# A change to a kernel

A Trainium2 kernel in raw Bass. Each change is traced through the code before it is run; then its result is given, and at the end why.

## The inputs

From the reference program:

~~~python
kernel_name = 'mk_decoder_preln_d2_seqx_r8_9c5384'
~~~

The reference program's inputs, by name, type and shape:

~~~text
x: float32 [16, 56, 256]
ctx_1024: float32 [16, 1500, 128]
L0_attn_Wq: float32 [256, 256]
L0_attn_bq: float32 [256]
L0_attn_Wk: float32 [256, 256]
L0_attn_bk: float32 [256]
L0_attn_Wv: float32 [256, 256]
L0_attn_bv: float32 [256]
L0_attn_Wo: float32 [256, 256]
L0_attn_bo: float32 [256]
L0_attn_alibi_slopes: float32 [16]
L0_xattn_Wq: float32 [256, 2048]
L0_xattn_Wk: float32 [128, 2048]
L0_xattn_Wv: float32 [128, 2048]
L0_xattn_Wo: float32 [2048, 256]
L0_xattn_gq: float32 [128]
L0_xattn_gk: float32 [128]
L0_ffn_factors: float32 [8, 256, 256]
L0_ffn_bias: float32 [256]
L1_attn_W_Q: float32 [256, 256]
L1_attn_W_K: float32 [128, 256]
L1_attn_W_V: float32 [128, 256]
L1_attn_W_O: float32 [256, 256]
L1_xattn_Wq: float32 [256, 256]
L1_xattn_bq: float32 [256]
L1_xattn_Wk: float32 [128, 256]
L1_xattn_bk: float32 [256]
L1_xattn_Wv: float32 [128, 256]
L1_xattn_bv: float32 [256]
L1_xattn_Wkv_dca: float32 [128, 512]
L1_xattn_bkv_dca: float32 [512]
L1_xattn_qn_w: float32 [16]
L1_xattn_qn_b: float32 [16]
L1_xattn_kn_w: float32 [16]
L1_xattn_kn_b: float32 [16]
L1_xattn_kn_dca_w: float32 [16]
L1_xattn_kn_dca_b: float32 [16]
L1_xattn_Wo: float32 [256, 256]
L1_xattn_bo: float32 [256]
L1_ffn_gate_w: float32 [16, 256]
L1_ffn_w1: float32 [16, 64, 256]
L1_ffn_w2: float32 [16, 256, 64]
L1_ffn_w3: float32 [16, 64, 256]
L1_ffn_ws_gate: float32 [256, 256]
L1_ffn_ws_up: float32 [256, 256]
L1_ffn_ws_down: float32 [256, 256]
L1_ffn_shared_gate_w: float32 [1, 256]
~~~

## The kernel

This version passes the check below. Parts that the changes do not touch are left out, as marked.

~~~python
from contextlib import ExitStack
import numpy as np
import concourse.bass as bass
from concourse import mybir
from concourse.alu_op_type import AluOpType as ALU
ACT = mybir.ActivationFunctionType
AX = mybir.AxisListType
F32 = mybir.dt.float32
F32R = mybir.dt.float32r
U32 = mybir.dt.uint32
P = 128
B, S, D = 16, 56, 256
R = 2 * S
# ... lines 14 to 17 left out
HM = 8
KC = D // P
W = HM * S
C = 1500
CD = 128
CR = 125
# ... lines 24 to 31 left out
ACC = [8, 0, 0] + [8] * (CT - 3)
# ... lines 33 to 35 left out
LAG, LESS, EXP, PV = 3, 1, 2, 3
# ... lines 37 to 43 left out
class Step:
    def __init__(self, sem, n=1):
        self.sem, self.n = sem, n
    def credit(self, eng):
        eng.sem_inc(self.sem, CREDIT * self.n)
    def done(self, index):
        return (index + 1 + CREDIT) * self.n
def wait(eng, step, index):
    eng.wait_ge(step.sem, step.done(index))
# ... lines 53 to 69 left out
def build(nc, a, out):
    ctx = ExitStack()
    with ctx:
# ... lines 73 to 77 left out
        def step(name, n=1):
            s = Step(sem(name), n)
            by_engine[name.split("_")[0]].append(s)
            return s
        PS = ctx.enter_context(nc.psum_tensor("PS", [P, 8, 512], F32))
        x = sb("x", [P, NT, D])
        ident = sb("ident", [P, P])
        ones = sb("ones", [P, P])
# ... lines 86 to 200 left out
        Qall = take(B, 2, W)
        take = region(S0, SREG)
        Sall = take(CT, 2 * W)
        take = region(M0, MREG)
        Mx = take(2 * W)
        Mb = take(2 * W)
        Zs = take(2 * W)
        rz = take(2 * W)
# ... lines 209 to 220 left out
        values_at = region(M0 + 4 * W, 4 * W)(6, H, HV), region(C0 + 1024 + C, CT * CD)(5, H, HV)
# ... lines 222 to 235 left out
        mcol = sb("mcol", [P, 8])
        zcol = sb("zcol", [P, 8])
        mdiag = sb("mdiag", [P, 7, P])
        take = region(M0, MREG)
        OTs = take(G, H, R)
        flat = mdiag[:, :, :].rearrange("p a q -> p (a q)")
# ... lines 242 to 273 left out
        pe_qhT, act_qhT, pe_qt, dve_qt = step("pe_qhT"), step("act_qhT"), step("pe_qt"), step("dve_qt")
        pe_vo, act_vo = step("pe_vo"), step("act_vo")
        sp_cxT = [step(f"sp_cxT{c}", 16) for c in range(CT // CHUNK)]
        sp_cxn = [step(f"sp_cxn{c}", 16) for c in range(CT // CHUNK)]
        act_whi, dve_wlo = sem("act_whi"), sem("dve_wlo")
        act_chi, dve_clo, act_qhi, dve_qlo = step("act_chi"), step("dve_clo"), step("act_qhi"), step("dve_qlo")
        pe_kp, act_sq, dve_ss = step("pe_kp"), step("act_sq"), step("dve_ss")
        pool_vek, pool_rk = step("pool_vek"), step("pool_rk")
# ... lines 282 to 291 stand in the diff
        pe_q1, dve_qs, act_q1s, dve_q1ss = step("pe_q1"), step("dve_qs"), step("act_q1s"), step("dve_q1ss")
        pool_q1v, pool_q1r, dve_q1n, pe_q1T = step("pool_q1v"), step("pool_q1r"), step("dve_q1n"), step("pe_q1T")
        act_q1, dve_q1m, dve_kmd = step("act_q1"), step("dve_q1m", 2), step("dve_kmd", 2)
        act_yh, pe_vd, dve_vd = sem("act_yh"), sem("pe_vd"), sem("dve_vd")
        pe_k1, act_k1c, act_k1s, dve_k1ss = step("pe_k1"), step("act_k1c"), step("act_k1s"), step("dve_k1ss")
        pool_k1v, pool_k1r, dve_k1n, pe_k1T, act_k1T = (
            step("pool_k1v"), step("pool_k1r"), step("dve_k1n"), step("pe_k1T"), step("act_k1T"))
# ... lines 299 to 311 left out
        def _(sp):
# ... lines 313 to 315 left out
            for dst, name in ((ident, "ident"), (wq0, "wq0"), (wk0, "wk0"), (wv0, "wv0"), (bqk0, "bqk0")):
# ... lines 317 to 325 left out
            def context(X):
                def part(b, c):
                    span = slice(c * CHUNK * CR, (c + 1) * CHUNK * CR)
                    sp.dma_start(cxT[:, span], a["ctxT"][b, :, span]).then_inc(sp_cxT[c].sem, 16)
                def part_rows(b, c):
                    span = slice(c * CHUNK * CR, (c + 1) * CHUNK * CR)
                    sp.dma_start(cxn[0:CR, c * CHUNK:(c + 1) * CHUNK, :],
                                 a["ctx"][b, span, :].rearrange("(t r) c -> r t c", r=CR)).then_inc(sp_cxn[c].sem, 16)
# ... lines 334 to 356 left out
            wait(sp, dve_ot, B - 1)
# ... lines 358 to 372 left out
            wait(sp, dve_ot, 2 * B - 1)
# ... lines 374 to 379 left out
        def _(pe):
            for s in by_engine["pe"]:
                s.credit(pe)
            def norm_T(js, L, bank=0):
                for g, j in enumerate(js):
                    wait(pe, dve_xn, L + j)
                    wait(pe, act_xT, L + j - 1)
                    for k in range(KC):
                        ins = pe.transpose(PS[:, bank, k * R:(k + 1) * R], xn[0:R, g, k * P:(k + 1) * P],
                                           ident[0:R, 0:R])
                    ins.then_inc(pe_xT.sem, 1)
            def project(left, right, row, bank, ready=None):
                if row is not None:
                    at = slice(32 * row, 32 * row + 1)
                    pe.matmul(PS[0:R, bank, 0:D], ones[at, 0:R], rows[at, :], start=True, stop=False)
                if ready is not None:
                    wait(pe, *ready)
                for n, (le, ri) in enumerate(zip(left, right)):
                    ins = pe.matmul(PS[0:R, bank, 0:D], le, ri, start=(row is None and n == 0), stop=(n == len(left) - 1))
                ins.then_inc(pe_y.sem, 1)
            def self_scores(js, U, J, ready):
                for g, j in enumerate(js):
                    for s, n in ready:
# ... lines 403 to 405 left out
                    for b in range(2):
                        for m in range(KC):
                            ins = pe.matmul(PS[SL * b:SL * b + SL, S_BANKS[g][m], 0:W], SA.qT[:, g, m, S * b:S * b + SL],
                                            SA.Km[:, g, b, 0 if U == NT else m], start=True, stop=True)
                    ins.then_inc(pe_s.sem, 1)
            def self_values(js, wv, width):
                half = width // 2
                for g, j in enumerate(js):
                    for b in range(2):
                        for k in range(KC):
                            odd_even = wv[:, k, :].rearrange("p (a e d) -> p e a d", e=2, d=HD)
                            for e in range(2):
                                ins = pe.matmul(PS[SL * e:SL * e + S, Q_BANKS[g], b * half:(b + 1) * half],
                                                xT[:, g, k, b * S:(b + 1) * S], odd_even[:, e],
                                                start=(k == 0), stop=(k == KC - 1), skip_group_check=True)
                    ins.then_inc(pe_v.sem, 1)
            def self_probabilities_T(js, U, ready):
                for g, j in enumerate(js):
                    wait(pe, *ready(j))
# ... lines 425 to 440 left out
            def context_out(js, U, V, wout, row):
# ... lines 442 to 446 left out
                for g, j in enumerate(js):
                    project([V.cT[:, g, k] for k in range(KC)], [wout[:, k, :] for k in range(KC)], row, S_BANKS[g][0],
                            ready=(act_cT, U + j))
# ... lines 450 to 483 left out
            def value_output(pairs, wvT, wo, V):
                for n in range(H // 2):
                    wait(pe, act_vo, V + n - 2)
                    for h in range(2):
                        ins = pe.matmul(PS[:, 6 + n % 2, h * D:(h + 1) * D], wvT[0:pairs, 2 * n + h, :], wo[0:pairs, 2 * n + h, :],
                                        start=True, stop=True, skip_group_check=True)
# ... lines 490 to 499 left out
            def tile_of(t, n_rows):
                return [c[:, t * CR:t * CR + n_rows] for c in (c_hi, c_lo)]
            def keys(b, t, half):
                K = b * CT + t
                context_part(0, b, t)
                for n in (0, 1) if half == 0 else (2, 3):
                    wait(pe, act_sq, K * 4 + n - 2)
                    three_passes(PS[0:CR, n % 2, :], tile_of(t, CR), [w[:, n * 512:(n + 1) * 512] for w in (w_hi, w_lo)])\
                        .then_inc(pe_kp.sem, 1)
            def scores(b, t):
# ... lines 510 to 514 left out
                for m in range(2):
                    ins = three_passes(PS[0:CR, 2 + m, 0:W], tile_of(t, CR), (q_hi[:, m, :], q_lo[:, m, :]))
                ins.then_inc(pe_sx.sem, 1)
            def keys_1(b, t):
# ... lines 519 to 524 left out
                pe.matmul(PS[0:n_rows, bank, 0:D], ones_r[:, 0:n_rows], b_hi, start=False, stop=True, skip_group_check=True)
                pe.matmul(PS[0:n_rows, bank, 0:D], ones_r[:, 0:n_rows], b_lo, start=False, stop=True, skip_group_check=True)\
                    .then_inc(pe_k1.sem, 1)
            def keys_1T(b, t):
# ... lines 529 to 531 left out
                for m in range(KC):
                    ins = pe.transpose(PS[:, 5, m * CR:m * CR + n_rows],
                                       centred(t)[0:n_rows, m * P:(m + 1) * P], ident[0:n_rows, 0:n_rows])
                ins.then_inc(pe_k1T.sem, 1)
            def scores_1(b, t):
# ... lines 537 to 539 left out
                for m in range(2):
                    ins = pe.matmul(PS[0:n_rows, 2 + m, 0:W], keyT[:, t % 3, m, 0:n_rows], Qall[:, b, m, :],
                                    start=True, stop=True)
                ins.then_inc(pe_sx.sem, 1)
            def weighted_values(b, t, odd):
                K = (B + b) * CT + t
                n_rows = rows_in(1, t)
                if t == 0:
                    wait(pe, act_un, B + b - 1)
                wait(pe, act_v, b * CT + t)
                wait(pe, act_p, K)
                for r in range(4):
                    for j in range(4):
                        h = 4 * r + j
                        ins = pe.matmul(PS[32 * j:32 * j + HV, 4, r * S:(r + 1) * S], value_tile(odd, t)[0:n_rows, h, :],
                                        Sall[0:n_rows, t, h * S:(h + 1) * S], start=(t == 0 and r == 0),
                                        stop=(t == CT - 1 and r == 3), skip_group_check=True)
                ins.then_inc(pe_pv.sem, 1)
            def sums_to_heads(b):
                wait(pe, act_un, B + b)
                wait(pe, act_mb, B + b + 1 if not isinstance(b, int) or b < B - 1 else B + b)
                wait(pe, dve_zr, b - 1)
                pe.matmul(PS[:, 6, 0:QW], zsel[:, :], un, start=True, stop=True).then_inc(pe_zs.sem, 1)
            def weighted_context(X, b, t):
# ... lines 564 to 567 left out
                if t == 0:
                    wait(pe, act_un, X * B + b - 1)
                wait(pe, act_p, K)
                for m in range(2):
                    ins = pe.matmul(PS[:, 4 + m, 0:W], cxn[0:n_rows, t, :], Sall[0:n_rows, t, m * W:(m + 1) * W],
                                    start=(t == 0), stop=(t == CT - 1))
                ins.then_inc(pe_pv.sem, 1)
            def maxima_T(u):
                wait(pe, dve_mxr, u * CT + CT - 1)
                for q in range(7):
# ... lines 578 to 589 stand in the diff
                    ins = pe.matmul(PS[:, 7, 4 * CR + q:4 * CR + q + 1], Zs[0:CR, q * P:(q + 1) * P], ones[0:CR, 0:1],
                                    start=True, stop=True, skip_group_check=True)
                ins.then_inc(pe_zc.sem, 1)
            def cross_attention(X):
                def iteration(b, stage, before, sums, odd=0):
                    u0 = X * B + b
                    for u in range(CT + LAG):
# ... lines 597 to 601 left out
                        if before and PV <= u < CT + PV:
# ... lines 603 to 608 left out
                        if u == 0 and (before or sums):
                            if X == 0:
                                wait(pe, act_rz, u0 - 3)
                            else:
                                wait(pe, dve_zr, b - 3)
                        if u == 0 and sums and X == 0:
                            sum_columns(u0 - 2)
# ... lines 616 to 622 stand in the diff
                            (scores, scores_1)[X](b, u - LAG)
# ... lines 624 to 630 stand in the diff
                iteration(1, True, True, False, 1)
                if X == 0:
                    with loop(pe, 2, B) as b:
                        iteration(b, True, True, True)
                else:
                    with loop(pe, 1, B // 2) as i:
                        iteration(2 * i, True, True, True, 0)
# ... lines 638 to 644 left out
            def tiles(i, more):
# ... lines 646 to 649 left out
                for u in range(4 * G + 3):
# ... lines 651 to 661 left out
                    if 2 <= u < 4 * G + 2:
# ... lines 663 to 665 left out
                        for h in range(4):
                            ins = pe.transpose(PS[:, 5 + n % 2, h * R:(h + 1) * R], qn_a[0:R, 4 * n + h, :],
                                               ident[0:R, 0:R])
                        ins.then_inc(pe_qhT.sem, 1)
                    if u >= 3:
# ... lines 671 to 673 left out
                        for h in range(4 * n, 4 * n + 4):
                            ins = pe.matmul(PS[:, 7, (h % 4) * R:(h % 4 + 1) * R], wkT_x0[:, h, :], qhT[:, h, :],
                                            start=True, stop=True, skip_group_check=True)
# ... lines 677 to 696 left out
            def dca_value_heads(n):
                if n >= 2:
                    pe.wait_ge(dve_vd, n - 1)
                for b in range(2):
                    ins = pe.matmul(PS[:, 5 + n % 2, b * D:(b + 1) * D], y_heads[:, 2 * n + b, :], wkv_d[:, D:2 * D],
                                    start=True, stop=True, skip_group_check=True)
# ... lines 703 to 747 left out
            for n in range(2):
# ... lines 749 to 751 left out
                for m in range(KC):
                    ins = pe.transpose(PS[:, 1, m * P:(m + 1) * P], kd[:, n, m * P:(m + 1) * P], ident[:, :])
# ... lines 754 to 793 left out
            def tiles(i, more):
                js = [i * G + g for g in range(G)]
                for g, j in enumerate(js):
# ... lines 797 to 799 left out
                    for b in range(2):
                        for m in range(KC):
                            at = m * HM * NDCA
                            ins = pe.matmul(PS[SL * b:SL * b + SL, S_BANKS[g][0], at:at + HM * NDCA],
                                            DCA.qT[:, g, m, S * b:S * b + SL], DCA.Km[:, g, b, m], start=True, stop=True,
                                            skip_group_check=True)
# ... lines 806 to 835 left out
            for j in range(NT):
                wait(pe, dve_ot, B + 2 * j + 1)
# ... lines 838 to 841 left out
            def tiles(i, more):
# ... lines 843 to 853 left out
                for g, j in enumerate(js):
                    wait(pe, dve_x, 6 * NT + i * G - 1)
                    for w, c, n in ((0, 0, 512), (0, 512, 512), (0, 1024, 256), (1, 0, 256), (1, 256, 512), (1, 768, 512)):
                        if (w, c) == (0, 0):
                            pe.wait_ge(dve_h.sem, dve_h.done(j - 1) - 2)
                        elif (w, c) == (0, 1024):
                            pe.wait_ge(dve_h.sem, dve_h.done(j - 1) - 1)
                        at = w * FA + c
                        for k in range(KC):
                            ins = pe.matmul(PS[0:R, 1 + at // 512, at % 512:at % 512 + n], xT[:, g, k],
                                            w13[:, k, w, c:c + n], start=(k == 0), stop=(k == KC - 1),
                                            skip_group_check=True)
# ... lines 866 to 893 left out
        def _(act):
# ... lines 895 to 901 left out
            def self_values(js, U, pairs):
                for g, j in enumerate(js):
                    wait(act, pe_v, U + j)
                    for e in range(2):
                        at = slice(SL * e, SL * e + S)
                        v = PS[at, Q_BANKS[g], 0:2 * pairs * HD].rearrange("p (b a d) -> p b a d", b=2, a=pairs)
                        ins = act.copy(SA.va[at, g, :, 0:pairs, e * HV:e * HV + HD], v)
# ... lines 909 to 917 left out
            def self_probabilities_T(js, U):
                for g, j in enumerate(js):
                    for n in range(2):
                        act.wait_ge(pe_pT.sem, pe_pT.done(U + j) - 1 + n)
                        act.copy(SA.PT[:, g, 4 * n:4 * n + 4, :], PS[:, S_BANKS[g][n], :].rearrange("p (h q) -> p h q", h=4))\
                           .then_inc(act_pT.sem, 1)
            def context_out(js, U, V, bias):
                for g, j in enumerate(js):
# ... lines 926 to 928 left out
                    if bias is not None:
                        act.activation(to[:, 0], c[:, 0], ACT.Identity, bias=bias[:, 0:1])
                        act.activation(to[:, 1], c[:, 1], ACT.Identity, bias=bias[:, 1:2]).then_inc(act_cT.sem, 1)
                    else:
                        act.copy(to, c).then_inc(act_cT.sem, 1)
# ... lines 934 to 940 left out
            def tiles(i, more):
                js = [i * G + g for g in range(G)]
                after = [j + G for j in js]
                self_values(js, 0, PAIRS)
                if more:
                    norm_T(after, 0)
# ... lines 947 to 949 left out
                if more:
                    queries_0(after)
# ... lines 952 to 958 left out
            def value_output(V):
                for n in range(H // 2):
                    wait(act, pe_vo, V + n)
                    act.copy(vo[:, 2 * n:2 * n + 2, :], PS[:, 6 + n % 2, :].rearrange("p (h d) -> p h d", h=2))\
                       .then_inc(act_vo.sem, 1)
            def squares(b, t, half):
                K = b * CT + t
                for n in (0, 1) if half == 0 else (2, 3):
                    wait(act, pe_kp, K * 4 + n)
                    if n in SUMMED[t]:
                        i = sum(SUMS[:t]) + SUMMED[t].index(n)
                        wait(act, dve_ss, b * sum(SUMS) + i - 2)
                        act.activation(sqr[0:CR, i % 2, :], PS[0:CR, n % 2, :], ACT.Square).then_inc(act_sq.sem, 1)
                    else:
                        wait(act, pool_vek, K - 2)
                        done = b * sum(ACC) + sum(ACC[:t]) + 4 * (n // 2)
                        for h in range(4):
                            wait(act, act_scrap, done + h - 1)
                            ins = act.activation(scrap[0:CR, :], PS[0:CR, n % 2, h * XD:(h + 1) * XD], ACT.Square,
                                                 accum_out=ssr[0:CR, t % 2, 4 * n + h:4 * n + h + 1])
                            ins.then_inc(act_scrap.sem, 1)
                        wait(act, act_scrap, done + 3)
                        act.sem_inc(act_sq.sem, 1)
            def key_squares_1(b, t, odd):
# ... lines 983 to 989 left out
                act.copy(centred(t)[0:n_rows, :], PS[0:n_rows, bank, 0:D]).then_inc(act_k1c.sem, 1)
                wait(act, pe_pv, (B + b - 2) * CT + t)
                act.copy(value_tile(odd, t)[0:n_rows, :, 1:HV],
                         PS[0:n_rows, bank, D:2 * D].rearrange("p (h d) -> p h d", h=H)).then_inc(act_v.sem, 1)
            def keys_T(b, t):
# ... lines 995 to 997 left out
                act.activation(keyT[:, t % 3, :, 0:n_rows], PS[:, 5, 0:KC * CR].rearrange("p (m r) -> p m r", m=KC)[:, :, 0:n_rows],
                               ACT.Identity, scale=lncol[:, 2:3], bias=lncol[:, 3:4]).then_inc(act_k1T.sem, 1)
            def keep_scores(b, t):
# ... lines 1001 to 1004 left out
                act.copy(Sall[0:n_rows, t, :].rearrange("p (m w) -> p m w", m=2), PS[0:n_rows, 2:4, 0:W])\
                   .then_inc(act_t.sem, 1)
            def split_context(X, b, c):
                span = slice(c * CHUNK * CR, (c + 1) * CHUNK * CR)
# ... lines 1009 to 1012 left out
                elif X == 1 and not at_first(b):
                    wait(act, pe_k1, last)
                act.copy(c_hi[:, span], cxT[:, span]).then_inc(act_chi.sem, 1)
            def split_queries(b):
                if not at_first(b):
                    wait(act, pe_sx, b * CT - 1)
                act.copy(q_hi[:, :, :], Qall[:, b]).then_inc(act_qhi.sem, 1)
# ... lines 1020 to 1022 left out
                if X == 0:
                    wait(act, pool_d, K)
                wait(act, dve_d, K)
                p = Sall[0:n_rows, t, :]
                act.activation(p, p, ACT.Exp, scale=scale).then_inc(act_p.sem, 1)
            def keep_maxima(X, b):
                u = X * B + b
                if X == 0 and not at_first(b):
# ... lines 1031 to 1043 stand in the diff
                    act.copy(Qall[:, b], PS[:, 4:6, 0:W]).then_inc(act_un.sem, 1)
                else:
                    wait(act, dve_ot, B + b - 1)
                    act.copy(un, PS[:, 4, 0:QW]).then_inc(act_un.sem, 1)
            def cross_attention(X):
                def iteration(b, stage, before, sums, ahead, odd=0):
                    for u in range(CT + LAG):
                        if stage and X == 0 and u == 2:
# ... lines 1052 to 1057 left out
                        if u == 1 and before:
                            keep_maxima(X, b - 1)
                        if X == 0 and u == EXP and before:
# ... lines 1061 to 1067 left out
                        if before and EXP + 1 - X <= u < CT + EXP:
                            probabilities(X, b - 1, u - EXP, (XD, HD)[X] ** -0.5)
                        if stage and X == 1 and u >= LAG:
                            keep_scores(b, u - LAG)
                        if u == CT + LAG - 1 and before:
                            keep_outputs(X, b - 1)
                        if u == LAG + 2 and sums and X == 0:
# ... lines 1075 to 1090 left out
            def stage_outputs(j):
                g = j % G
                if j < G:
                    wait(act, dve_ot, B - 1)
                else:
                    wait(act, pe_y, NT + 2 * ROWS_AT[j // G - 1] + g)
                act.copy(OTs[:, g, :, 0:S], Qall[:, 2 * j].rearrange("p m (h s) -> p (m h) s", h=HM)).then_inc(act_ots.sem, 1)
            act.wait_ge(sp_wx0, 8 * 16)
            act.copy(w_hi[:, :], wk_x0).then_inc(act_whi, 1)
            act.wait_ge(dve_wlo, 1)
            value_output(0)
            def tiles(i, more):
# ... lines 1103 to 1106 left out
                for u in range(4 * G + 2):
# ... lines 1108 to 1115 left out
                    if u >= 2:
# ... lines 1117 to 1119 left out
                        act.copy(qhT[:, 4 * n:4 * n + 4, :], PS[:, 5 + n % 2, 0:4 * R].rearrange("p (h r) -> p h r", h=4))\
# ... lines 1121 to 1132 left out
            act.copy(y_heads.rearrange("p b (h t) -> p b h t", h=HM),
                     ydT.rearrange("p (b t) -> p b t", b=B).unsqueeze(2).broadcast_to([P, B, HM, NDCA])).then_inc(act_yh, 1)
            act.copy(w_hi[:, D:2 * D], wv_x1)
# ... lines 1136 to 1139 left out
            act.copy(w_hi[:, 0:D], wk_x1).then_inc(act_whi, 1)
            act.wait_ge(dve_setup, 22)
            act.copy(b_hi, bk_x1[0:1, :]).then_inc(act_whi, 1)
            act.copy(ones_r, ones[0:1, :]).then_inc(act_whi, 1)
# ... lines 1144 to 1181 left out
            def tiles(i, more):
                js = [i * G + g for g in range(G)]
                after = [j + G for j in js]
# ... lines 1185 to 1228 left out
        def _(dve):
            for s in by_engine["dve"]:
                s.credit(dve)
            def norm(js, L, J):
# ... lines 1233 to 1240 left out
                for g, j in enumerate(js):
                    wait(dve, pool_rs, L + j)
                    wait(dve, pe_xT, L + j - G)
                    dve.tensor_scalar(xn[0:R, g, :], x[0:R, j, :], lnmv[0:R, g, 0:1], lnrs[0:R, g:g + 1],
                                      ALU.subtract, ALU.mult).then_inc(dve_xn.sem, 1)
            def head_sel(T):
                return hmask[:, :].unsqueeze(2).broadcast_to([P, HM, T])
            def less_largest(js, U, V, banks, largest, z):
                for g, j in enumerate(js):
# ... lines 1250 to 1254 left out
                    dve.tensor_tensor(z(g), s, top_of.unsqueeze(3).broadcast_to([P, KC, HM, V.T]), ALU.subtract)\
                       .then_inc(dve_z.sem, 1)
            def normal_context(js, U, V):
                for g, j in enumerate(js):
# ... lines 1259 to 1262 left out
                    if U == NT:
                        dve.tensor_tensor(V.cx[:, g, :].rearrange("p (h m d) -> p m h d", h=HM, m=KC),
                                          o[:, :, 0:HD].rearrange("p (m h) d -> p m h d", m=KC),
                                          V.rc[:, g, :].rearrange("p (m h) -> p m h", m=KC).unsqueeze(3)
                                          .broadcast_to([P, KC, HM, HD]), ALU.mult).then_inc(dve_cx.sem, 1)
                    else:
                        dve.tensor_tensor(V.cx[:, g, :].rearrange("p (h d) -> p h d", h=H), o[:, :, 0:HD],
                                          V.rc[:, g, :].unsqueeze(2).broadcast_to([P, H, HD]), ALU.mult)\
                           .then_inc(dve_cx.sem, 1)
            def self_banks(g):
                return PS[:, S_BANKS[g][0]:S_BANKS[g][1] + 1, 0:W]
# ... lines 1274 to 1281 left out
            dve.tensor_tensor(abias[:, :, :], rel[:, :].unsqueeze(1).broadcast_to([P, H, S]),
                              slopes[:, :].unsqueeze(2).broadcast_to([P, H, S]), ALU.mult).then_inc(dve_setup, 1)
            dve.wait_ge(dve_setup, 1)
            def masked_keys_0(js):
                for g, j in enumerate(js):
                    wait(dve, pe_k, j)
                    for b in range(2):
                        for m in range(KC):
                            kb = PS[:, K_BANKS[g], m * R + b * S:m * R + b * S + S]
                            dve.scalar_tensor_tensor(SA.Km[:, g, b, m].rearrange("p (h t) -> p h t", h=HM), kb.unsqueeze(1).broadcast_to([P, HM, S]),
                                                     bqk0[:, 1, m:m + 1], head_sel(S), ALU.add, ALU.mult)\
                               .then_inc(dve_km0.sem, 1)
            def tiles(i, more):
                js = [i * G + g for g in range(G)]
                after = [j + G for j in js]
                if more:
                    norm(after, 0, 0)
# ... lines 1299 to 1305 left out
                for g, j in enumerate(js):
                    wait(dve, act_e, j)
                    z = SA.Z[:, g, :, 0:S]
                    dve.tensor_tensor(z, z, causal[:, :].unsqueeze(1).broadcast_to([P, H, S]), ALU.mult)\
                       .then_inc(dve_p.sem, 1)
                if more:
                    masked_keys_0(after)
# ... lines 1313 to 1318 left out
            def by_head(row):
                return row.rearrange("p (m h) -> p m h", m=2).unsqueeze(3).broadcast_to([row.shape[0], 2, HM, S])
            def key_norms(b, t):
                K = b * CT + t
                wait(dve, pool_vek, K - 2)
                for i, n in enumerate(SUMMED[t]):
                    wait(dve, act_sq, K * 4 + n)
                    dve.tensor_reduce(ssr[0:CR, t % 2, 4 * n:4 * n + 4],
                                      sqr[0:CR, (sum(SUMS[:t]) + i) % 2, :].rearrange("p (h d) -> p h d", h=4), AX.X, ALU.add)\
                       .then_inc(dve_ss.sem, 1)
            def scores(b, t):
# ... lines 1330 to 1335 left out
                dve.tensor_tensor(Sall[0:CR, t, :].rearrange("p (m h s) -> p m h s", m=2, h=HM),
                                  PS[0:CR, 2:4, 0:W].rearrange("p m (h s) -> p m h s", h=HM),
                                  by_head(rkr[0:CR, t % 6, :]), ALU.mult).then_inc(dve_t.sem, 1)
            def running_maximum(X, b, t):
# ... lines 1340 to 1345 left out
                if t == 0:
                    wait(dve, pe_mT, X * B + b - 1)
                    dve.tensor_copy(Mx[0:CR, :], Sall[0:CR, 0, :]).then_inc(dve_mxr.sem, 1)
# ... lines 1349 to 1352 left out
            def sum_probabilities(X, b, t):
                K = (X * B + b) * CT + t
                n_rows = rows_in(X, t)
                wait(dve, act_p, K)
                if t == 0:
                    wait(dve, pe_zc, X * B + b - 1)
                    dve.tensor_copy(Zs[0:CR, :], Sall[0:CR, 0, :]).then_inc(dve_sum.sem, 1)
                else:
                    wait(dve, dve_sum, K - 1)
                    dve.tensor_tensor(Zs[0:n_rows, :], Zs[0:n_rows, :], Sall[0:n_rows, t, :], ALU.add)\
# ... lines 1363 to 1374 stand in the diff
                    dve.tensor_reduce(mcol[:, 4 * (bank - 6):4 * (bank - 6) + n],
                                      PS[:, bank, 0:n * CR].rearrange("p (a r) -> p a r", a=n), AX.X, ALU.max)\
                       .then_inc(dve_mcol.sem, 1)
                wait(dve, dve_mcol, u)
            def reciprocal_sums(u):
                wait(dve, pe_zc, u)
                dve.reciprocal(zcol[:, 0:7], PS[:, 7, 4 * CR:4 * CR + 7]).then_inc(dve_zcol.sem, 1)
            def outputs_1(b, odd):
# ... lines 1383 to 1385 left out
                wait(dve, act_un, B + b)
                o = Qall[:, b - odd, 0, :].rearrange("p (r z s) -> p r z s", r=4, z=2)[:, :, odd]
                dve.tensor_tensor(o, un.rearrange("p (r s) -> p r s", r=4), rzb.rearrange("p (r s) -> p r s", r=4), ALU.mult)\
                   .then_inc(dve_ot.sem, 1)
            def outputs(X, b):
                wait(dve, act_rz, X * B + b)
                wait(dve, act_un, X * B + b)
                o = Qall[:, b].rearrange("p m w -> p (m w)")
                dve.tensor_tensor(o, o, rz[:, :], ALU.mult).then_inc(dve_ot.sem, 1)
            def split_context(X, b, c):
                span = slice(c * CHUNK * CR, (c + 1) * CHUNK * CR)
# ... lines 1397 to 1408 left out
            def normal_keys(b, t):
# ... lines 1410 to 1413 left out
                dve.tensor_tensor(k, k, spread(rkr[0:n_rows, t % 6, :], n_rows, HD), ALU.mult).then_inc(dve_k1n.sem, 1)
            def less_maximum(X, b, t):
                K = (X * B + b) * CT + t
                n_rows = rows_in(X, t)
                if t == 0:
                    wait(dve, act_mb, X * B + b)
                wait(dve, dve_mxr, K)
                s = Sall[0:n_rows, t, 0:DIFF[X]]
                dve.tensor_tensor(s, s, Mb[0:n_rows, 0:DIFF[X]], ALU.subtract).then_inc(dve_d.sem, 1)
            def cross_attention(X):
                def iteration(b, stage, before, sums, ahead, odd=0):
                    u0 = X * B + b
                    for u in range(CT + LAG):
                        if stage and X == 1 and u == 0:
                            key_sums(b, 0)
                        if u == 0 and before:
# ... lines 1430 to 1440 stand in the diff
                            key_norms(b, u)
                        if stage and X == 1 and 2 <= u < CT + 2:
                            normal_keys(b, u - 2)
                        if stage and X == 1 and 1 <= u < CT:
                            key_sums(b, u)
                        for c in split_now(X, b, u, stage, ahead):
                            split_context(X, *c)
                        if before and 0 <= u - LESS < CT:
                            less_maximum(X, b - 1, u - LESS)
                        if X == 0 and before and PV <= u < CT + PV:
                            sum_probabilities(X, b - 1, u - PV)
                        if stage and X == 0 and u >= LAG:
                            scores(b, u - LAG)
                            running_maximum(X, b, u - LAG)
                        if stage and X == 1 and u > LAG:
# ... lines 1456 to 1464 stand in the diff
                            else:
                                outputs_1(b - 2, odd)
                for c in range(CT // CHUNK):
                    split_context(X, 0, c)
                iteration(0, True, False, False, True)
                iteration(1, True, True, False, True)
                if X == 0:
# ... lines 1472 to 1482 left out
            dve.tensor_scalar(wkT_x0, wkT_x0, gqk[:, 0:1], gqk[:, 1:2], ALU.mult, ALU.mult).then_inc(dve_setup, 1)
            dve.wait_ge(act_whi, 1)
            dve.tensor_tensor(w_lo[:, :], wk_x0, w_hi[:, :].bitcast(F32), ALU.subtract).then_inc(dve_wlo, 1)
            def tiles(i, more):
# ... lines 1487 to 1490 left out
                for u in range(4 * G + 3):
# ... lines 1492 to 1499 left out
                    if 1 <= u <= 4 * G:
# ... lines 1501 to 1503 left out
                        dve.tensor_tensor(qn_a[0:R, 4 * n:4 * n + 4, :], PS[0:R, 1 + n, :].rearrange("p (h d) -> p h d", h=4),
                                          rq_a[0:R, g, 4 * n:4 * n + 4].unsqueeze(2).broadcast_to([R, 4, XD]), ALU.mult)\
# ... lines 1506 to 1523 left out
            def centre(v, n, at):
# ... lines 1525 to 1528 left out
                dve.tensor_scalar(mean[:, 0:n], mean[:, 0:n], 1.0 / HD, None, ALU.mult).then_inc(dve_setup, 1)
                dve.wait_ge(dve_setup, at + 2)
                dve.tensor_tensor(v, v, mean[:, 0:n].unsqueeze(2).broadcast_to([P, n, HD]), ALU.subtract)\
                   .then_inc(dve_setup, 1)
            def dca_value_heads(n):
                dve.wait_ge(pe_vd, n + 1)
                v = dca_values[:, 2 * n:2 * n + 2].rearrange("p b m (h d) -> p (b m) h d", h=HM)
                dve.tensor_tensor(v[:, :, :, 0:HD], PS[:, 5 + n % 2, :].rearrange("p (z h d) -> p z h d", z=2 * KC, h=HM),
                                  hmask[:, :].unsqueeze(1).unsqueeze(3).broadcast_to([P, 2 * KC, HM, HD]), ALU.mult)\
# ... lines 1538 to 1544 left out
            dve.tensor_scalar(mixed, mixed, 8 ** -0.5, None, ALU.mult).then_inc(dve_setup, 1)
# ... lines 1546 to 1557 left out
            dve.tensor_copy(dca_values.rearrange("p b m (h d) -> p (b m) h d", h=HM)[:, :, :, HD],
                            hmask[:, :].unsqueeze(1).broadcast_to([P, B * KC, HM])).then_inc(dve_setup, 1)
# ... lines 1560 to 1576 left out
            for n in range(2):
                dve.wait_ge(pool_kd, 2 * n + 2)
                dve.tensor_tensor(kd[:, n, :].rearrange("p (h d) -> p h d", h=H), kd[:, n, :].rearrange("p (h d) -> p h d", h=H),
                                  spread(rs1a[:, n, :], P, HD), ALU.mult).then_inc(dve_kd, 1)
# ... lines 1581 to 1585 left out
            def rotate(js):
                for g, j in enumerate(js):
                    wait(dve, pe_q, NT + j)
                    q = PS[:, Q_BANKS[g], 0:2 * KC * R].rearrange("p (z r) -> p z r", z=2 * KC)
                    along = lambda tab: tab[:, :].unsqueeze(1).broadcast_to([P, KC, R])
                    dve.tensor_tensor(rope[:, 0], q[:, 0:KC], along(cosT), ALU.mult).then_inc(dve_rope.sem, 1)
                    dve.tensor_tensor(rope[:, 1], q[:, KC:2 * KC], along(sinT), ALU.mult).then_inc(dve_rope.sem, 1)
                    wait(dve, pe_k, NT + j)
                    dve.tensor_tensor(rope[:, 2, 0], PS[:, K_BANKS[g], 0:R], cosT[:, :], ALU.mult).then_inc(dve_rope.sem, 1)
                    dve.tensor_tensor(rope[:, 2, 1], PS[:, K_BANKS[g], R:2 * R], sinT[:, :], ALU.mult).then_inc(dve_rope.sem, 1)
# ... lines 1596 to 1599 left out
                    for b in range(2):
                        dve.tensor_tensor(SA.Km[:, g, b, 0].rearrange("p (h t) -> p h t", h=HM),
                                          rope[:, 2, 0, b * S:(b + 1) * S].unsqueeze(1).broadcast_to([P, HM, S]),
                                          head_sel(S), ALU.mult).then_inc(dve_km1.sem, 1)
# ... lines 1604 to 1614 left out
            def dca_normal_queries(js):
                for g, j in enumerate(js):
                    wait(dve, pool_q1r, j)
                    q = qs[0:R, g, :].rearrange("p (h d) -> p h d", h=H)
                    dve.tensor_tensor(q, q, spread(rs1a[0:R, g, :], R, HD), ALU.mult).then_inc(dve_q1n.sem, 1)
# ... lines 1620 to 1627 left out
            def tiles(i, more):
                js = [i * G + g for g in range(G)]
                after = [j + G for j in js]
# ... lines 1631 to 1649 left out
            def tiles(i, more):
                js = [i * G + g for g in range(G)]
                after = [j + G for j in js]
# ... lines 1653 to 1678 left out
            def tiles(i, more):
# ... lines 1680 to 1693 left out
                for g, j in enumerate(js):
# ... lines 1695 to 1703 left out
                    dve.wait_ge(dve_tw.sem, dve_tw.done(j) - 2)
                    dve.reciprocal(tw[0:R, g, 1:2], tw[0:R, g, 0:1]).then_inc(dve_tw.sem, 1)
                    dve.wait_ge(dve_tw.sem, dve_tw.done(j) - 1)
# ... lines 1707 to 1710 left out
                    for n in range(2):
                        dve.tensor_scalar(hot[0:R, g, n, :], eidx[0:R, :], topf[0:R, g, n:n + 1], tw[0:R, g, 2 + n:3 + n],
                                          ALU.is_equal, ALU.mult).then_inc(dve_hot.sem, 1)
                    wait(dve, dve_hot, j)
                    dve.tensor_tensor(comb[0:R, g, 0:E], hot[0:R, g, 0, :], hot[0:R, g, 1, :], ALU.add).then_inc(dve_comb.sem, 1)
                    dve.tensor_scalar(comb[0:R, g, E:EW], lg[0:R, g, E:E + 1].broadcast_to([R, EW - E]), 1.0, 0.25,
                                      ALU.add, ALU.mult).then_inc(dve_comb.sem, 1)
                for g, j in enumerate(js):
# ... lines 1719 to 1722 left out
                    dve.scalar_tensor_tensor(flat_h, th[0:R, g, :], 1.0, h1, ALU.add, ALU.mult).then_inc(dve_h.sem, 1)
                    dve.wait_ge(dve_h.sem, dve_h.done(j) - 2)
                    dve.tensor_tensor(flat_h, flat_h, h3, ALU.mult).then_inc(dve_h.sem, 1)
                    dve.wait_ge(dve_h.sem, dve_h.done(j) - 1)
# ... lines 1727 to 1740 left out
        def _(pool):
# ... lines 1742 to 1744 left out
            pool.memset(ones[:, :], 1.0).then_inc(pool_init, 1)
# ... lines 1746 to 1777 left out
            def less_maximum(X, b, t):
                K = (X * B + b) * CT + t
                n_rows = rows_in(X, t)
                if t == 0:
                    wait(pool, act_mb, X * B + b)
# ... lines 1783 to 1788 left out
                pool.tensor_tensor(s, s, Mb[0:n_rows, DIFF[X]:], ALU.subtract).then_inc(pool_d.sem, 1)
# ... lines 1790 to 1809 left out
            def stage_outputs(j):
                g = j % G
                if j < G:
                    wait(pool, dve_ot, B - 1)
# ... lines 1814 to 1849 left out
            for n in range(2):
                pool.wait_ge(dve_kd, 2 * n + 2)
                pool.tensor_scalar(ss1a[:, n, :], ss1a[:, n, :], 1.0 / HD, 1e-6, ALU.mult, ALU.add).then_inc(pool_kd, 1)
# ... lines 1853 to 1860 left out
            def rsqrt_rows(to, v, rows, n, ready_v, ready_r, index):
                pool.sem_inc(pool_beat, 1)
                pool.tensor_scalar(v, v, 1.0 / HD, 1e-6, ALU.mult, ALU.add).then_inc(ready_v.sem, 1)
# ... lines 1864 to 1881 left out
def layout(v):
    f = {n: np.asarray(t) for n, t in v.items()}
    def chunks(w):
# ... lines 1885 to 1939 left out
    out.update(
        ident=np.eye(P, dtype=np.float32),
# ... lines 1942 to 1961 left out
~~~

## The check

Each version is built for the chip and then run in the instruction-level simulator with its race detector on. The run must end, and the outputs must be finite and agree with the reference within bounds. A version can fail by a data race, a semaphore race, a deadlock, NaN or inf, wrong values, a read of memory that it has not written, or a refusal by the build. The simulator fills memory that was never written with NaN and refuses most reads of bytes that still belong to an earlier tile.

## Change 1, to the kernel above

~~~diff
--- before.py
+++ after.py
@@ -282,10 +282,9 @@
         pe_sx, dve_t, dve_mxr = step("pe_sx"), step("dve_t"), step("dve_mxr")
         pool_d, dve_d, act_p, dve_sum, pe_pv = (
             step("pool_d"), step("dve_d"), step("act_p"), step("dve_sum"), step("pe_pv"))
-        pe_mT, dve_mcol, dve_diag, pe_mb, act_mb = (
-            step("pe_mT"), step("dve_mcol", 2), step("dve_diag", 2), step("pe_mb", 2), step("act_mb", 2))
-        pe_zc, dve_zcol, dve_zdiag, pe_zb, act_rz, act_un, dve_ot = (
-            step("pe_zc"), step("dve_zcol"), step("dve_zdiag", 2), step("pe_zb", 2), step("act_rz"), step("act_un"), step("dve_ot"))
+        pe_mT, dve_mcol, pe_mb, act_mb = step("pe_mT"), step("dve_mcol", 2), step("pe_mb", 2), step("act_mb", 2)
+        pe_zc, dve_zcol, pe_zb, act_rz, act_un, dve_ot = (
+            step("pe_zc"), step("dve_zcol"), step("pe_zb", 2), step("act_rz"), step("act_un"), step("dve_ot"))
         act_ots, pool_ots = step("act_ots"), step("pool_ots")
         sp_wx1, pe_kd, dve_kd, act_kd, pool_kd, pe_kdT = (
             sem("sp_wx1"), sem("pe_kd"), sem("dve_kd"), sem("act_kd"), sem("pool_kd"), sem("pe_kdT"))
@@ -578,12 +577,16 @@
                     ins = pe.transpose(PS[:, 6 + q // 4, (q % 4) * CR:(q % 4 + 1) * CR], Mx[0:CR, q * P:(q + 1) * P],
                                        ident[0:CR, 0:CR])
                 ins.then_inc(pe_mT.sem, 1)
-            def to_all_partitions(ready, u, done):
-                for m in range(2):
-                    pe.wait_ge(ready.sem, ready.done(u) - 1 + m)
-                    pe.matmul(PS[:, 6 + m, 0:W], ones[:, :],
-                              mdiag[:, :, :].rearrange("p a q -> p (a q)")[:, m * W:(m + 1) * W], start=True, stop=True)\
-                        .then_inc(done.sem, 1)
+            def to_all_partitions(col, done):
+                for m, chunks in enumerate((range(0, 4), range(4, 7))):
+                    if col is mcol:
+                        pe.wait_ge(dve_mcol.sem, dve_mcol.done(done[1]) - 1 + m)
+                    elif m == 0:
+                        wait(pe, dve_zcol, done[1])
+                    for q in chunks:
+                        ins = pe.matmul(PS[:, 6 + m, q % 4 * P:(q % 4 + 1) * P], col[:, q:q + 1].broadcast_to([P, P]), ident[:, :],
+                                        start=True, stop=True, skip_group_check=True)
+                    ins.then_inc(done[0].sem, 1)
             def sum_columns(u):
                 wait(pe, dve_sum, u * CT + CT - 1)
                 for q in range(7):
@@ -616,7 +619,7 @@
                         if u == 0 and before:
                             maxima_T(u0 - 1)
                         if u == 1 and before:
-                            to_all_partitions(dve_diag, u0 - 1, pe_mb)
+                            to_all_partitions(mcol, (pe_mb, u0 - 1))
                         if stage and X == 0 and u < CT:
                             keys(b, u, 1)
                         if u >= LAG and stage:
@@ -624,7 +627,7 @@
                         if u == LAG + 2 and sums and X == 0:
                             if before:
                                 wait(pe, act_mb, u0 - 1)
-                            to_all_partitions(dve_zdiag, u0 - 2, pe_zb)
+                            to_all_partitions(zcol, (pe_zb, u0 - 2))
                         if u == LAG + 2 and sums and X == 1:
                             sums_to_heads(b - 2)
                 iteration(0, True, False, False, 0)
@@ -1031,13 +1034,13 @@
                     wait(act, pool_d, u * CT - 1)
                 if X == 1 or not at_first(b):
                     wait(act, dve_d, u * CT - 1)
-                for m in range(2):
+                for m, n in enumerate((512, 2 * W - 512)):
                     act.wait_ge(pe_mb.sem, pe_mb.done(u) - 1 + m)
-                    act.copy(Mb[0:CR, m * W:(m + 1) * W], PS[0:CR, 6 + m, 0:W]).then_inc(act_mb.sem, 1)
+                    act.copy(Mb[0:CR, m * 512:m * 512 + n], PS[0:CR, 6 + m, 0:n]).then_inc(act_mb.sem, 1)
             def keep_sums(u):
                 wait(act, pe_zb, u)
                 wait(act, dve_ot, u - 1)
-                act.copy(rz[:, :].rearrange("p (m w) -> p m w", m=2), PS[:, 6:8, 0:W]).then_inc(act_rz.sem, 1)
+                act.copy(rz[:, :], PS[:, 6:8, :].rearrange("p a n -> p (a n)")[:, 0:2 * W]).then_inc(act_rz.sem, 1)
             def keep_outputs(X, b):
                 wait(act, pe_pv, (X * B + b) * CT + CT - 1)
                 if X == 0:
@@ -1363,12 +1366,6 @@
                        .then_inc(dve_sum.sem, 1)
             def spread(v, rows, T):
                 return v.unsqueeze(2).broadcast_to([rows, H, T])
-            def diagonal(col, after, n, done):
-                wait(dve, after, n)
-                for q in (slice(0, 4), slice(4, 7)):
-                    size = q.stop - q.start
-                    dve.tensor_tensor(mdiag[:, q, :], ident[:, :].unsqueeze(1).broadcast_to([P, size, P]),
-                                      col[:, q].unsqueeze(2).broadcast_to([P, size, P]), ALU.mult).then_inc(done.sem, 1)
             def maxima(u):
                 wait(dve, pe_mT, u)
                 for bank, n in ((6, 4), (7, 3)):
@@ -1430,11 +1427,6 @@
                             maxima(u0 - 1)
                         if u == 0 and sums and X == 0:
                             reciprocal_sums(u0 - 2)
-                        if u == 0 and before:
-                            if X == 0:
-                                diagonal(mcol, pe_zb, u0 - 3, dve_diag)
-                            else:
-                                diagonal(mcol, pe_mb, u0 - 2, dve_diag)
                         if stage and X == 0 and u == 2:
                             split_queries(b)
                         if stage and X == 0 and u < CT:
@@ -1456,9 +1448,6 @@
                             running_maximum(X, b, u - LAG - 1)
                         if stage and X == 1 and u == CT + LAG - 1:
                             running_maximum(X, b, u - LAG)
-                        if u == LAG + 1 and sums and X == 0:
-                            wait(dve, dve_zcol, u0 - 2)
-                            diagonal(zcol, pe_mb, u0 - 1 if before else u0 - 2, dve_zdiag)
                         if u == LAG + 3 and sums:
                             if X == 0:
                                 outputs(X, b - 2)
~~~

### Trace

1. Hunks, in diff order.
 - Steps: `dve_diag` and `dve_zdiag` are dropped. `pe_mT`, `dve_mcol`(2), `pe_mb`(2), `act_mb`(2), `pe_zc`, `dve_zcol`, `pe_zb`(2) stay.
 - PE `to_all_partitions`: the stationary operand becomes a broadcast column of `mcol` or `zcol`, the moving one `ident`. Four matmuls go to bank 6 and three to bank 7, 128 columns each. It waits on `dve_mcol` or `dve_zcol`.
 - Two PE call sites, at u == 1 and u == LAG + 2.
 - ACT `keep_maxima` and `keep_sums`: the split 448 + 448 becomes 512 + 384.
 - DVE: `diagonal` is removed, with its calls at u == 0 and u == LAG + 1 and their waits on `pe_zb`, `pe_mb`, `dve_zcol`.

2. Is the arithmetic the same? Before, out[p, 128q + j] = sum over k of 1 * ident[k, j] * col[k, q] = col[j, q]. Now lhsT[k, p] = col[k, q] and rhs = ident[k, j], so out[p, j] = col[j, q]. `maxima` writes `mcol[:, 0:4]` and `mcol[:, 4:7]` on all 128 partitions, and `zcol[:, 0:7]` comes from 128 partitions too. Column 7 is never read. The values agree.

3. Shapes. S = 56 and W = 448, so 2W = 896 = 7 * 128. Bank 6 gets q = 0..3, columns 0..511; bank 7 gets q = 4..6, columns 0..383. `Mb[0:CR, 0:512]` takes 512 columns and `Mb[0:CR, 512:896]` takes n = 896 - 512 = 384. For `rz`, banks 6 and 7 flatten to 1024 contiguous columns and 0:896 covers all seven chunks. Each matmul writes 128 fp32 columns inside one bank. Every matmul is its own group with start and stop, and `first_mm` clears bits, not data, so a later chunk does not lose an earlier one.

4. Is the zero-step stationary operand legal? Partition step is one row; the free dim has step 0 and count 128. The Trainium skill asks only that dim 0 carry the partitions, and it allows column steps that include 0 even for fast weight load, which fp32 does not use. Nothing printed points to a refusal.

5. `mcol` read after write. `dve_mcol` has n = 2: `done(u) - 1` is met by the bank 6 reduce and `done(u)` by the bank 7 reduce. Both increments are on the producing DVE instructions, and DVE is strict FIFO. Chunks 0..3 need only `mcol[:, 0:4]`, and chunks 4..6 come after m = 1. Ordered.

6. `mcol` overwrite by the next `maxima`. In the preceding iteration DVE runs `less_maximum` with `wait(dve, act_mb, X * B + b)` at t == 0. ACT's copies waited `pe_mb.done(u) - 1 + m`, which follows the matmuls that read `mcol`. That chain puts the next write after the old read.

7. `zcol`. PE's `wait(pe, dve_zcol, done[1])` follows the reciprocal that writes it. Before the next reciprocal, DVE runs `outputs`, with `wait(dve, act_rz, X * B + b)`; ACT's `keep_sums` waited `pe_zb`. The overwrite is ordered as well.

8. Waits that left with `diagonal`. `pe_zb` u0 - 3 and `pe_mb` u0 - 2 protected `mdiag`, which this stage no longer writes. But `diagonal` also stood at a position on DVE: the removed block at u == 0 came after
 `maxima(u0 - 1)` and `reciprocal_sums(u0 - 2)`.
 So `dve_diag` reaching its count used to imply that the reciprocal had finished. What implies it now?

9. Take X = 0, b = 2, so u0 = 2. PE at u == 0 runs `sum_columns(0)`, which writes `PS[:, 7, 4 * CR + q]`, columns 500..506 of bank 7, and then `maxima_T(1)`, which writes banks 6 and 7. DVE at u == 0 reduces bank 6 (first `dve_mcol` increment), reduces bank 7 (second), waits `dve_mcol`, then runs `dve.reciprocal(zcol[:, 0:7], PS[:, 7, 4 * CR:4 * CR + 7])`, a read of bank 7 on all partitions. PE at u == 1 runs `to_all_partitions(mcol, (pe_mb, 1))`: its m = 1 half waits only for the second `dve_mcol` increment, then writes bank 7, columns 0..383. The reciprocal comes after that increment on DVE.

10. Does another PE wait before the m = 1 matmuls cover the reciprocal? `dve_zcol` is awaited only at u == LAG + 2 = 5. `wait(pe, act_rz, u0 - 3)` at u == 0 concerns the previous sums. If `keys(b, 1, 0)` precedes at u == 1 (its call is left out), it waits `act_sq` up to index (12b + 1) * 4 - 1, the last square of tile 0. ACT's tile 0 squares wait `dve_ss` at b * sum(SUMS) + i - 2 with i = 0 or 1, still the preceding b's sums. (`done` steps by four per half, so tile 0 has one summed group per half.) DVE's first `dve_ss` of this b is in `key_norms(b, 0)`, after the reciprocal, but ACT first asks for it in tile 1's squares, whose release reaches PE through `keys(b, 1, 1)`, printed after `to_all_partitions`. `context_part` is left out; its wait is unknown.

11. Columns 0..383 and 500..506 are disjoint, so no value is overwritten. The Trainium skill states that a TensorE write and a VectorE read of one bank and quadrant collide even at disjoint columns, and that guarding must go by bank and quadrant. Both accesses cover all four quadrants. On the printed lines nothing orders this pair.

12. Would it overlap in time? PE probably has key matmuls between, gated by ACT squares, so the seven-column reciprocal would often be finished. That is timing, not an order.

13. Remaining bank uses. The m = 0 write of bank 6 follows the bank 6 reduce, while DVE may read bank 7: different banks. `to_all_partitions(zcol, ...)` follows `wait(pe, act_mb, u0 - 1)`, so `keep_maxima` has read both banks. The next bank 6 and 7 writes follow `wait(pe, act_rz, u0 - 3)`. At X = 1 `reciprocal_sums` is not called, so the pair from step 9 does not arise there. These close.

14. Deadlock? PE at u == 1 needs `dve_mcol`, which needs `pe_mT` from PE's u == 0. At u == 5 PE needs `dve_zcol`, which needs `pe_zc`, also from u == 0. No cycle appears.

15. Weighing. Values, shapes and column hazards hold. The one fault found is bank 7, X = 0, from b = 2: the write in `to_all_partitions` against the read in `reciprocal_sums`, whose order went with `diagonal`. It is a possible overlap, not a certain one, and a left-out wait or a checker that looks only at bytes could let it through. The forecast is a PSUM bank conflict.

Verdict before the run: it fails with a data race (chance of passing: 41 in 100).

### Result

The version failed with a data race.

~~~text
PsumBankConflict: PSUM bank conflict (core 0): PE WRITE(PS) and the earlier DVE READ(PS) both use PSUM bank 7, partitions 0-31, and nothing orders them: the earlier instruction is DVE instruction #365 and engine PE is only synchronized with DVE instructions through #364.
Prior Instruction I-10248 : DVE Reciprocal wait:S[pe_zc]>=R[DVE_tmp_10245] out=[dt.float32@zcol_set:[[8, 128], [1, 7]]] in=[dt.float32@PS_set+4084:[[4096, 128], [1, 7]]]  update:S[dve_zcol]++1
Current Instruction I-1694 :  PE Matmult wait:S[dve_mcol]>=R[PE_tmp_1684] out=[dt.float32@PS_set+3584:[[4096, 128], [1, 128]]] in=[dt.float32@ident_set:[[128, 128], [1, 128]], dt.float32@mcol_set+4:[[8, 128], [0, 128]]] start_tensor_calc=True stop_tensor_calc=True tile_size=(128, 128) tile_position=(0, 0) 
~~~

## Trying a fix

Steps 8 to 11 found this fault: DVE instruction #365 is the `Reciprocal` reading `PS_set+4084`, and the PE write at `PS_set+3584` knows DVE only through #364. Both use bank 7. PE must await `dve_zcol` for `u0 - 2` before the maxima's matmuls; only X == 0 with `sums` needs it.

~~~diff
--- before.py
+++ after.py
@@ -620,4 +620,6 @@
                             maxima_T(u0 - 1)
                         if u == 1 and before:
+                            if sums and X == 0:
+                                wait(pe, dve_zcol, u0 - 2)
                             to_all_partitions(mcol, (pe_mb, u0 - 1))
                         if stage and X == 0 and u < CT:
~~~

The reciprocal increments `dve_zcol` on completion, so PE writes bank 7 only after that read. DVE needs `pe_zc` and `pe_mT` for it, both issued by PE at u == 0, so no cycle forms. The later wait on the same count stays satisfied, and the next increment comes after `act_rz`, hence after both waits. The remaining risk is a second conflict in left-out lines, hidden by the first; the printed waits make that unlikely. Chance of passing: 86 in 100.

The patched version passed the check.

The run confirms that the patched version builds, ends and passes; it was not run on a chip. The patch cures the fault and keeps the whole change. It orders slightly more than needed, since the bank 6 half now waits for the reciprocal too, an overlap given up. "PE must await `dve_zcol`" is too strong: only the bank 7 half needs that order. Calling `reciprocal_sums` before `maxima` on DVE would not be enough by itself: the reciprocal waits only for `pe_zc`, and after `sum_columns` PE goes on to write bank 7 in `maxima_T`, so DVE would have to await `pe_mT` before the reciprocal as well. That variant is untested.

## Why change 1 failed

By the Trainium skill's PSUM page, TensorE and VectorE accesses are to be ordered by bank and quadrant, even at disjoint columns. In the passing kernel PE waited for `dve_diag`, which `diagonal(mcol, ...)` incremented after the reciprocal on DVE; removing it removed that order. On a chip an overlap would raise `PSUM_COLLISION`, and colliding reads mostly return wrong data, here the reciprocals of the sums.

The trace in hindsight. The forecast was right, by the true cause. Steps 8 and 9 decided it: the position of the removed block on DVE, then a bank 7 write released before the reciprocal. Steps 9 and 11 hold.

Step 10 rested partly on left-out lines: the call of `keys(b, 1, 0)`, the wait in `context_part`, the contents of `SUMMED`. The message settles that doubt for the reported pair. It also shows that the checker judges by bank, the doubt in step 15. Step 12 guessed at timing, which no run shows. The b = 2 of step 9 is likely, since the message does not name b. The patched version settles the legality asked about in step 4 for the build and the simulator.

To carry over. When a change removes an instruction that another engine waited on, list the earlier instructions on the same engine that the wait also covered, and, where no other wait orders them, check their accesses against what the waiting engine reads or writes next: SBUF by bytes, PSUM by bank and quadrant, disjoint columns included.
